# A change to a kernel

A Trainium2 kernel in Tile for eight cores. Each change is traced through the code before it is run; then its result is given, and at the end why.

## The inputs

From the reference program:

~~~python
kernel_name = 'mk_macaron_d1_jaxref_r4_9c28f5'
~~~

The reference program's inputs, by name, type and shape, before any split over the cores:

~~~text
L0_attn_x: bfloat16 [2, 2048, 256]
L0_attn_Wq: bfloat16 [256, 256]
L0_attn_Wk: bfloat16 [256, 256]
L0_attn_Wv: bfloat16 [256, 256]
L0_attn_bv: bfloat16 [256]
L0_attn_Wo: bfloat16 [256, 256]
L0_attn_bo: bfloat16 [256]
L0_ffn_W_fc: bfloat16 [1024, 256]
L0_ffn_W_proj: bfloat16 [256, 1024]
~~~

## The kernel

This version passes the check below.

~~~python
import ml_dtypes
import numpy as np
import concourse.bass as bass
from concourse import mybir
BF = mybir.dt.bfloat16
F32 = mybir.dt.float32
OP = mybir.AluOpType
ACT = mybir.ActivationFunctionType
AX = mybir.AxisListType
GB = 3
E = 256
NF = 1024
EPS = 1e-5
EXP_SCALE = 0.25
def input_shard_spec():
    return {}
def _spike_thresholds():
    beta, thr, steps = 0.9, 1.0, 5
    def count(y):
        m, n = 0.0, 0
        for _ in range(steps):
            reset = 1.0 if m > thr else 0.0
            m = beta * m + y - reset * thr
            n += 1 if m > thr else 0
        return n
    out = []
    for k in range(steps):
        lo, hi = 0.0, 4.0
        for _ in range(200):
            mid = 0.5 * (lo + hi)
            if count(mid) > k:
                hi = mid
            else:
                lo = mid
        out.append(float(lo))
    return out
def _rope_tables():
    h = np.arange(128) % 8
    inv = 1.0 / 10000.0 ** ((2 * h).astype(np.float64) / 16.0)
    tab = np.zeros((8, 128, 2, 2, 128), np.float32)
    for r in range(8):
        for hf in range(2):
            pos = 1024 * hf + 128 * r + np.arange(128)
            ang = (pos[None, :].astype(np.float32) * inv[:, None].astype(np.float32)).astype(np.float64)
            tab[r, :, hf, 0, :] = np.cos(ang)
            tab[r, :, hf, 1, :] = np.sin(ang)
    return tab.reshape(8 * 128, 512)
def kernel(tc, ins, outs):
    nc = tc.nc
    THR = _spike_thresholds()
    x_d, wq_d, wk_d, wv_d = ins["L0_attn_x"], ins["L0_attn_Wq"], ins["L0_attn_Wk"], ins["L0_attn_Wv"]
    bv_d, wo_d, bo_d = ins["L0_attn_bv"], ins["L0_attn_Wo"], ins["L0_attn_bo"]
    wfc_d, wpj_d = ins["L0_ffn_W_fc"], ins["L0_ffn_W_proj"]
    out_d = outs[0]
    rope_d = nc.inline_tensor(_rope_tables(), name="rope_tab")
    ident_d = nc.inline_tensor(np.eye(128).astype(ml_dtypes.bfloat16), name="ident_tab")
    pid = nc.sync.partition_id()
    import contextlib
    es = contextlib.ExitStack()
    with es:
        cst = es.enter_context(tc.tile_pool(name="cst", bufs=1))
        wk = es.enter_context(tc.tile_pool(name="wk", bufs=3))
        pp = es.enter_context(tc.tile_pool(name="pp", bufs=6))
        ps_s = es.enter_context(tc.tile_pool(name="ps_s", bufs=2, space=bass.MemoryType.PSUM))
        ps_a = es.enter_context(tc.tile_pool(name="ps_a", bufs=1, space=bass.MemoryType.PSUM))
        ps_m = es.enter_context(tc.tile_pool(name="ps_m", bufs=7 - 2 * GB, space=bass.MemoryType.PSUM))
        xs = {}
        for b in range(2):
            for hf in range(2):
                xs[b, hf] = cst.tile([128, E], BF, name=f"x_{b}_{hf}")
        def load_x(b, hf):
            nc.sync.dma_start(out=xs[b, hf][:], in_=x_d[b, bass.ds(pid * 128 + 1024 * hf, 128), :])
        ident = cst.tile([128, 128], BF, name="ident")
        wfc = cst.tile([128, 8, E], BF, name="wfc")
        wpj = cst.tile([128, 2, NF], BF, name="wpj")
        wqkv = cst.tile([128, 3, 2, E], BF, name="wqkv")
        rope = cst.tile([128, 2, 2, 128], F32, name="rope")
        wo = cst.tile([128, 2, E], BF, name="wo")
        bvr = cst.tile([1, E], BF, name="bvr")
        bo_t = cst.tile([128, E], BF, name="bo_t")
        bo10 = cst.tile([128, E], F32, name="bo10")
        x10 = {k: cst.tile([128, E], F32, name=f"x10_{k[0]}_{k[1]}") for k in xs}
        nc.scalar.dma_start(out=ident[:], in_=ident_d[:, :])
        nc.scalar.dma_start(out=wfc[:, 0:4, :], in_=wfc_d[0:512, :].rearrange("(t p) e -> p t e", p=128))
        nc.scalar.dma_start(out=wfc[:, 4:8, :], in_=wfc_d[512:1024, :].rearrange("(t p) e -> p t e", p=128))
        nc.scalar.dma_start(out=wpj[:], in_=wpj_d[:, :].rearrange("(t p) e -> p t e", p=128))
        load_x(0, 0)
        load_x(0, 1)
        for i, w in enumerate((wq_d, wk_d, wv_d)):
            nc.sync.dma_start(out=wqkv[:, i, :, :], in_=w[:, :].rearrange("(t p) e -> p t e", p=128))
        nc.sync.dma_start(
            out=rope[:].rearrange("p a b c -> p (a b c)"), in_=rope_d[bass.ds(pid * 128, 128), :]
        )
        nc.sync.dma_start(out=bvr[:], in_=bv_d[:].rearrange("(o e) -> o e", o=1))
        nc.sync.dma_start(out=wo[:], in_=wo_d[:, :].rearrange("(t p) e -> p t e", p=128))
        nc.sync.dma_start(out=bo_t[:], in_=bo_d[:].rearrange("(o e) -> o e", o=1).to_broadcast([128, E]))
        load_x(1, 0)
        load_x(1, 1)
        mhalf = cst.tile([128, 1], F32, name="mhalf")
        nc.gpsimd.memset(mhalf[:], -0.5)
        es.enter_context(tc.manual_schedule())
        full_cols = [0]
        tail = [False]
        LAST = (1, 1)
        qkr, vr, orv, gat = {}, {}, {}, {}
        for b in range(2):
            for hf in range(2):
                qkr[b, hf] = cst.tile([128, 8, 256], BF, name=f"qkr_{b}_{hf}")
                vr[b, hf] = cst.tile([16, 8, 2, 128], BF, name=f"vr_{b}_{hf}")
                if (b, hf) == LAST:
                    for n in range(2):
                        gat[b, hf, n] = cst.tile([64, 8, E], BF, name=f"gat_{b}_{hf}_{n}")
                else:
                    gat[b, hf, 0] = cst.tile([128, 8, E], BF, name=f"gat_{b}_{hf}")
                for c in range(2):
                    orv[b, hf, c] = cst.tile([128, 8, 32], F32, name=f"orv_{b}_{hf}_{c}")
        vaug = {}
        for b in range(2):
            for hf in range(2):
                vaug[b, hf] = cst.tile([128, 8, 2, 32], BF, name=f"vaug_{b}_{hf}")
                nc.gpsimd.memset(vaug[b, hf][:], 1.0)
        for k in qkr:
            nc.vector.memset(qkr[k][:], 0.0)
        shared = [t[:] for g in (qkr, vr, orv, gat) for t in g.values()]
        cc = es.enter_context(
            tc.collective(replica_groups=[list(range(8))], shared_outs=shared, sems=20)
        )
        sem_i = [0]
        def next_sem():
            s = cc.sems[sem_i[0]]
            sem_i[0] += 1
            return s
        front_mode = [0]
        def scratch(dt, cols):
            n = 2048 // (4 if dt == F32 else 2)
            if front_mode[0] is not None:
                front_mode[0] += 1
                if front_mode[0] % 3:
                    return ps_s.tile([128, GB * n], dt, tag="s", name="psb")
            return ps_m.tile([128, n], dt, tag="m", name="pm")
        accs = ps_a.tile([128, 2, 256], F32, tag="acc", name="accs")
        wfcT = cst.tile([128, 2, NF], BF, name="wfcT")
        wpjT = cst.tile([128, 8, E], BF, name="wpjT")
        wqk = cst.tile([128, 2, 2, 2, 128], BF, name="wqk")
        wv = cst.tile([128, 2, 2, 128], BF, name="wv")
        woT = cst.tile([128, 2, E], BF, name="woT")
        woc = cst.tile([128, 2, 2, 128], BF, name="woc")
        bv_t = cst.tile([128, 2], F32, name="bv_t")
        bvp = cst.tile([1, 2, 128], BF, name="bvp")
        one = cst.tile([1, 1], BF, name="one")
        def w_fc(hh):
            ps = scratch(BF, 1024)
            for eh in range(2):
                for f in range(4):
                    o = (eh * 4 + f) * 128
                    nc.tensor.transpose(ps[:, o : o + 128], wfc[:, 4 * hh + f, 128 * eh : 128 * eh + 128], ident[:])
            nc.scalar.copy(wfcT[:, 0, 512 * hh : 512 * hh + 512], ps[:, 0:512])
            nc.vector.tensor_copy(wfcT[:, 1, 512 * hh : 512 * hh + 512], ps[:, 512:1024])
        def w_pj(hh):
            ps = scratch(BF, 1024)
            for f in range(4):
                for dh in range(2):
                    o = (f * 2 + dh) * 128
                    ft = 4 * hh + f
                    nc.tensor.transpose(ps[:, o : o + 128], wpj[:, dh, 128 * ft : 128 * ft + 128], ident[:])
            src = ps[:, 0:1024].rearrange("p (t e) -> p t e", t=4)
            (nc.vector.tensor_copy if hh else nc.scalar.copy)(wpjT[:, 4 * hh : 4 * hh + 4, :], src)
        def w_qkv(i):
            ps = scratch(BF, 512)
            for eh in range(2):
                for hh in range(2):
                    o = (eh * 2 + hh) * 128
                    nc.tensor.transpose(ps[:, o : o + 128], wqkv[:, i, hh, 128 * eh : 128 * eh + 128], ident[:])
            for eh in range(2):
                src = ps[:, eh * 256 : eh * 256 + 256]
                if i < 2:
                    src = src.rearrange("p (S u h two) -> p two u S h", S=8, u=2, two=2)
                    for par in range(2):
                        nc.scalar.copy(wqk[:, i, eh, par, :].rearrange("p (u S h) -> p u S h", u=2, S=8), src[:, par])
                else:
                    nc.scalar.copy(
                        wv[:, eh, :, :].rearrange("p u (S d) -> p u S d", S=8),
                        src.rearrange("p (S u d) -> p u S d", S=8, u=2),
                    )
        def w_bv():
            nc.vector.memset(one[:], 1.0)
            nc.vector.tensor_copy(
                bvp[:].rearrange("p u (S d) -> p u S d", S=8), bvr[:].rearrange("p (S u d) -> p u S d", S=8, u=2)
            )
            ps = scratch(F32, 2)
            for u in range(2):
                nc.tensor.matmul(ps[:, u : u + 1], bvp[:, u, :], one[:], start=True, stop=True)
            nc.vector.tensor_copy(bv_t[:], ps[:, 0:2])
        def w_o():
            wov = wo[:].rearrange("p t (S u d) -> p t u S d", S=8, u=2)
            for t in range(2):
                nc.gpsimd.tensor_copy(woc[:, t, :, :].rearrange("p u (S d) -> p u S d", S=8), wov[:, t])
            yield 1
            ps = scratch(BF, 512)
            for u in range(2):
                for t in range(2):
                    o = (u * 2 + t) * 128
                    nc.tensor.transpose(ps[:, o : o + 128], woc[:, t, u, :], ident[:])
            nc.vector.tensor_copy(woT[:].rearrange("p u e -> p (u e)"), ps[:, 0:512])
        def layer_norm(src, p0, n, out, eps, slack):
            rows = slice(p0, p0 + n)
            st = wk.tile([128, 6], F32, tag="st", name="st")
            mv = wk.tile([128, 2], F32, tag="mv", name="mv")
            rs = wk.tile([128, 2], F32, tag="rs", name="rs")
            xn = wk.tile([128, E], BF, tag="xn", name="xn")
            xnT = wk.tile([128, 2, 128], BF, tag="xnT", name="xnT")
            nc.vector.bn_stats(st[rows], src[rows])
            nc.vector.bn_aggr(mv[rows], st[rows])
            nc.vector.tensor_scalar_add(rs[rows, 0:1], mv[rows, 1:2], eps)
            nc.gpsimd.tensor_tensor(rs[rows, 1:2], rs[rows, 0:1], mhalf[rows], op=OP.pow)
            yield 1.5 if slack else 1
            nc.vector.tensor_scalar(
                xn[rows], src[rows], scalar1=mv[rows, 0:1], scalar2=rs[rows, 1:2], op0=OP.subtract, op1=OP.mult
            )
            if slack and not tail[0]:
                yield 1
            pt = scratch(BF, 256)
            for eh in range(2):
                nc.tensor.transpose(
                    pt[:, 128 * eh : 128 * eh + n], xn[rows, 128 * eh : 128 * eh + 128], ident[rows, rows]
                )
            nc.vector.tensor_copy(
                xnT[:, :, 0:n], pt[:, 0:256].rearrange("p (a b) -> p a b", a=2)[:, :, 0:n]
            )
            out.append(xnT)
            yield 1
        def ffn(xnT, p0, n, resid, dst, idle):
            rows = slice(p0, p0 + n)
            h = wk.tile([128, 8, 128], BF, tag="h", name="h")
            r = wk.tile([128, 8, 128], BF, tag="r", name="r")
            for half in range(2):
                pf = scratch(F32, 512)
                for f4 in range(4):
                    ft = half * 4 + f4
                    for eh in range(2):
                        nc.tensor.matmul(
                            pf[:, f4 * n : f4 * n + n],
                            wfcT[:, eh, 128 * ft : 128 * ft + 128],
                            xnT[:, eh, 0:n],
                            start=eh == 0,
                            stop=eh == 1,
                        )
                full_cols[0] += 8 * n
                rr = r[:, half * 4 : half * 4 + 4, 0:n]
                hh = h[:, half * 4 : half * 4 + 4, 0:n]
                pv = pf[:, 0 : 4 * n].rearrange("p (a b) -> p a b", a=4)
                if idle or tail[0]:
                    nc.scalar.activation(rr, pv, ACT.Relu)
                    nc.vector.tensor_mul(hh, rr, rr)
                else:
                    nc.vector.tensor_scalar_max(rr, pv, 0.0)
                    nc.vector.tensor_mul(hh, rr, rr)
                yield 1
            if not (idle or tail[0]):
                yield 1
            py = scratch(F32, 512)
            for ft in range(8):
                nc.tensor.matmul(
                    py[rows, 0:E], h[:, ft, 0:n], wpjT[:, ft, :], start=ft == 0, stop=ft == 7
                )
                full_cols[0] += E
                if ft == 3 and not (idle or tail[0]):
                    yield -1
            cur = resid
            for t in THR:
                nc.vector.scalar_tensor_tensor(
                    dst[rows], py[rows, 0:E], t, cur[rows], op0=OP.is_gt, op1=OP.add
                )
                cur = dst
            yield 2.5
        x1s = {}
        def stage1(b, hf, front, vfront=False):
            x = xs[b, hf]
            x1 = cst.tile([128, E], F32, name=f"x1_{b}_{hf}")
            o = []
            yield from layer_norm(x, 0, 128, o, EPS, not front)
            yield from ffn(o[0], 0, 128, x10[b, hf], x1, front)
            yield from layer_norm(x1, 0, 128, o, 100.0 * EPS, not front)
            xnT = o[1]
            t1 = wk.tile([128, 2, 2, 128], BF, tag="t1", name="t1")
            t2 = wk.tile([128, 2, 2, 128], BF, tag="t2", name="t2")
            qks = wk.tile([128, 2, 2, 128], BF, tag="qks", name="qks")
            pt = scratch(F32, 512)
            full_cols[0] += 1024
            for par in range(2):
                for i in range(2):
                    c = (par * 2 + i) * 128
                    for eh in range(2):
                        nc.tensor.matmul(
                            pt[:, c : c + 128], wqk[:, i, eh, par, :], xnT[:, eh, :], start=eh == 0, stop=eh == 1
                        )
            for k, tt in enumerate((t1, t2)):
                tab = rope[:, hf, k, :].unsqueeze(1).to_broadcast([128, 4, 128])
                nc.vector.tensor_mul(
                    tt[:].rearrange("p a i t -> p (a i) t"), pt[:, 0:512].rearrange("p (a t) -> p a t", a=4), tab
                )
            nc.vector.tensor_sub(qks[:, 0], t1[:, 0], t2[:, 1])
            nc.vector.tensor_add(qks[:, 1], t1[:, 1], t2[:, 0])
            sem = next_sem()
            inc = 0
            for rep in range(2):
                for u in range(2):
                    g = 32 * (2 * rep + u)
                    inc += cc.remote_dma_broadcast_einops(
                        qkr[b, hf][g : g + 16, :, :],
                        qks[64 * u : 64 * u + 64, :, :, :].rearrange("p a i t -> p a (i t)"),
                        remote_sem=sem,
                        rearrange="R (S h) a f -> S (a h) R f",
                        sizes={"h": 8, "a": 2},
                    )
            yield 1
            pv = scratch(F32, 256)
            vs = wk.tile([128, 2, 128], BF, tag="vs", name="vs")
            for u in range(2):
                for eh in range(2):
                    nc.tensor.matmul(
                        pv[:, u * 128 : u * 128 + 128], wv[:, eh, u, :], xnT[:, eh, :], start=eh == 0, stop=eh == 1
                    )
            for u in range(2):
                if vfront:
                    nc.scalar.activation(
                        vs[:, u, :], pv[:, u * 128 : u * 128 + 128], ACT.Identity, bias=bv_t[:, u : u + 1]
                    )
                else:
                    nc.vector.tensor_scalar_add(vs[:, u, :], pv[:, u * 128 : u * 128 + 128], bv_t[:, u : u + 1])
            inc += cc.remote_dma_broadcast_einops(
                vr[b, hf][:], vs[:], remote_sem=sem, rearrange="R (S d) u f -> S d R u f"
            )
            cc.wait_inc(sem, inc, acquire=[qkr[b, hf][:], vr[b, hf][:]])
            nc.gpsimd.tensor_tensor(x1[:], x1[:], bo10[:], op=OP.add)
            x1s[b, hf] = x1
            yield 3
            pvt = scratch(BF, 256)
            for j in range(8):
                for u in range(2):
                    c = (j * 2 + u) * 16
                    nc.tensor.transpose(pvt[:, c : c + 16], vr[b, hf][0:16, j, u, :], ident[0:16, 0:16])
            nc.vector.tensor_copy(
                vaug[b, hf][:, :, :, 0:16], pvt[:, 0:256].rearrange("p (j u d) -> p j u d", j=8, u=2)
            )
        def stage2(b, hf, ns, idle):
            p0, m = 64 * ns[0], 64 * len(ns)
            onT = wk.tile([128, 2, 128], BF, tag="onT", name="onT")
            for k, n in enumerate(ns):
                ov = orv[b, hf, n][:].rearrange("p (a x) i -> p a x i", x=2)
                rd = wk.tile([128, 4, 32], F32, tag="rd", name="rd")
                nc.vector.reciprocal(rd[:], ov[:, :, 1, :])
                nc.vector.tensor_mul(
                    onT[:, :, 64 * k : 64 * k + 64].rearrange("p u (n i) -> p u n i", n=2),
                    ov[:, :, 0, :].rearrange("p (u n) i -> p u n i", u=2),
                    rd[:].rearrange("p (u n) i -> p u n i", u=2),
                )
                yield 1.5 if k + 1 < len(ns) else (1 if tail[0] else 2)
            rows = slice(p0, p0 + m)
            po = scratch(F32, 256)
            for u in range(2):
                nc.tensor.matmul(po[rows, 0:E], onT[:, u, 0:m], woT[:, u, :], start=u == 0, stop=u == 1)
            x2 = wk.tile([128, E], F32, tag="x2", name="x2")
            nc.vector.scalar_tensor_tensor(
                x2[rows], po[rows, 0:E], 10.0, x1s[b, hf][rows], op0=OP.mult, op1=OP.add
            )
            o = []
            yield from layer_norm(x2, p0, m, o, 100.0 * EPS, not idle)
            ot = wk.tile([128, E], BF, tag="ot", name="ot")
            yield from ffn(o[0], p0, m, x2, x2, idle)
            if idle or tail[0]:
                nc.scalar.mul(ot[rows], x2[rows], 0.1)
            else:
                nc.vector.tensor_scalar_mul(ot[rows], x2[rows], 0.1)
            sem = next_sem()
            key = (b, hf, ns[0])
            inc = cc.remote_dma_broadcast_einops(gat[key][:], ot[rows], remote_sem=sem, repeat="R p f -> S p R f")
            cc.wait_inc(sem, inc, acquire=[gat[key][:]])
            nc.sync.dma_start(
                out=out_d[b, 1024 * hf : 1024 * hf + 1024, :].rearrange("(R p) e -> p R e", p=128)[rows],
                in_=gat[key][:],
            )
        def unit_groups(hf):
            k0 = 8 * hf
            bank = {}
            for u in range(2):
                bank["A", u] = [(k0, u, 0, 0)]
                bank["B", u] = [(k0 + 1, u, 1, 0), (k0 + 7, u, 7, 448)]
                bank["C", u] = [(k0 + 2, u, 2, 0), (k0 + 6, u, 6, 384)]
                bank["D", u] = [(k0 + 3, u, 3, 0), (k0 + 5, u, 5, 320)]
                bank["E", u] = [(k0 + 4, u, 4, 0)]
            dg = [[("A", 0), ("A", 1), ("B", 0)], [("B", 1), ("C", 0), ("C", 1)], [("D", 0), ("D", 1)], [("E", 0), ("E", 1)]]
            groups = [([bank[k] for k in g], True) for g in dg]
            full = [[(kb, u, 0, 0)] for kb in range(8 * hf) for u in range(2)]
            groups += [(full[i : i + GB], False) for i in range(0, len(full), GB)]
            return groups
        KR = 32
        class Unit:
            def __init__(self, k, b, hf, n):
                self.b, self.hf, self.n = b, hf, n
                self.acc = accs[:, k % 2, :]
                self.groups = unit_groups(hf)
                self.first = {0: True, 1: True}
                self.left = [sum(it[1] == u for g, _ in self.groups for bk in g for it in bk) for u in range(2)]
        def scores(un, g, fill):
            sc = ps_s.tile([128, GB * 512], F32, tag="s", name="sc")
            for _ in range(fill):
                nc.tensor.matmul(sc[:, 0:512], ident[:], wfcT[:, 0, 0:512], start=True, stop=True)
            qt = qkr[un.b, un.hf]
            used = set()
            for bi, bank in enumerate(g):
                u = bank[0][1]
                rt = u if u not in used else u + 2
                used.add(rt)
                for kb, _, S0, off in bank:
                    o = bi * 512 + off
                    nc.tensor.matmul(
                        sc[:, o : o + 64 * (8 - S0)],
                        qkr[un.b, kb // 8][32 * rt : 32 * rt + KR, kb % 8, 128:256],
                        qt[32 * rt : 32 * rt + KR, S0:8, 64 * un.n : 64 * un.n + 64],
                        start=True,
                        stop=True,
                    )
            return sc
        def expo(un, g, diag, sc):
            P = pp.tile([128, GB, 512], BF, tag="P", name="P")
            nb = len(g)
            w = 256 if g[0][0][2] == 4 else 512
            nc.scalar.activation(
                P[:, 0:nb, 0:w],
                sc[:].rearrange("p (a c) -> p a c", a=GB)[:, 0:nb, 0:w],
                ACT.Exp,
                scale=EXP_SCALE,
            )
            if diag:
                def mask(v, c):
                    nc.gpsimd.affine_select(
                        out=v, in_=v, pattern=[[0, c], [1, 64]], compare_op=OP.is_ge,
                        fill=0.0, base=64 * un.n, channel_multiplier=-1,
                    )
                mask(P[:, 0:nb, 0:64], nb)
                offs = [(bi, bk[1][3]) for bi, bk in enumerate(g) if len(bk) > 1]
                while offs:
                    bi, o = offs.pop(0)
                    c = 1
                    while offs and offs[0] == (bi + c, o):
                        offs.pop(0)
                        c += 1
                    mask(P[:, bi : bi + c, o : o + 64], c)
            return P
        def pv(un, g, P):
            for bi, bank in enumerate(g):
                for kb, u, S0, off in bank:
                    nS = 8 - S0
                    Pv = P[:, bi, off : off + 64 * nS].rearrange("p (S nh i) -> p nh S i", nh=2, i=32)
                    un.left[u] -= 1
                    for nh in range(2):
                        q = (u * 2 + nh) * 32
                        nc.tensor.matmul(
                            un.acc[q : q + 32, 32 * S0 : 256],
                            vaug[un.b, kb // 8][:, kb % 8, u, :],
                            Pv[:, nh],
                            start=un.first[u],
                            stop=un.left[u] == 0,
                            tile_position=(0, q),
                        )
                    un.first[u] = False
        def send_acc(un):
            os_ = wk.tile([128, 256], F32, tag="os", name="os")
            nc.vector.tensor_copy(os_[:], un.acc)
            sem = next_sem()
            key = (un.b, un.hf, un.n)
            inc = cc.remote_dma_broadcast_einops(
                orv[key][:],
                os_[:].rearrange("p (S i) -> p S i", S=8),
                remote_sem=sem,
                rearrange="R (a d) S i -> S (R d) a i",
                sizes={"a": 8, "d": 16},
            )
            cc.wait_inc(sem, inc, acquire=[orv[key][:]])
        def w_o_job():
            yield from w_o()
        def warm(n):
            for _ in range(n):
                nc.tensor.matmul(
                    accs[:].rearrange("p a b -> p (a b)"), ident[:], wfcT[:, 0, 0:512], start=True, stop=True
                )
        ja = stage1(0, 0, True, True)
        jb = stage1(0, 1, True)
        next(ja)
        w_fc(0)
        w_fc(1)
        next(ja)
        nc.scalar.mul(x10[0, 0][:], xs[0, 0][:], 10.0)
        next(jb)
        next(ja)
        next(jb)
        next(ja)
        w_pj(0)
        w_pj(1)
        next(jb)
        next(ja)
        next(ja)
        w_qkv(0)
        w_qkv(1)
        nc.scalar.mul(x10[0, 1][:], xs[0, 1][:], 10.0)
        next(jb)
        w_qkv(2)
        warm(3)
        next(ja)
        w_bv()
        next(ja)
        nc.scalar.mul(bo10[:], bo_t[:], 10.0)
        nc.scalar.mul(x10[1, 0][:], xs[1, 0][:], 10.0)
        nc.scalar.mul(x10[1, 1][:], xs[1, 1][:], 10.0)
        next(ja)
        warm(4)
        for _ in ja:
            pass
        front_mode[0] = None
        order = [(0, 0, 0), (0, 0, 1), (0, 1, 0), (0, 1, 1), (1, 0, 0), (1, 0, 1), (1, 1, 0), (1, 1, 1)]
        units = [Unit(k, *o) for k, o in enumerate(order)]
        steps = [(un, gi) for un in units for gi in range(len(un.groups))]
        LAG = 3
        FILL = 700
        N = len(steps)
        starts = [
            (0, True, jb),
            (5, False, w_o_job()),
            (6, False, stage1(1, 0, False)),
            (14, False, stage1(1, 1, False)),
            (18, False, stage2(0, 0, [0, 1], False)),
            (31, False, stage2(0, 1, [0, 1], False)),
            (41, False, stage2(1, 0, [0, 1], False)),
            (51, False, stage2(1, 1, [0], False)),
        ]
        jobs = []
        scs, Ps = {}, {}
        def do_scores(i, fill=0):
            un, gi = steps[i]
            scs[i] = scores(un, un.groups[gi][0], fill)
        def do_pv(i):
            un, gi = steps[i]
            pv(un, un.groups[gi][0], Ps.pop(i))
            if gi == len(un.groups) - 1:
                send_acc(un)
        hold = [None]
        def run_jobs(i):
            used = False
            for job in list(jobs):
                ready, pe, gen = job
                if ready > i or (pe and (used or hold[0] not in (None, gen)) and not tail[0]):
                    continue
                used = used or pe
                try:
                    d = next(gen)
                    if pe:
                        hold[0] = gen if d < 0 else None
                    job[0] = i + int(abs(d))
                    job[1] = d == int(d)
                except StopIteration:
                    jobs.remove(job)
                    if pe:
                        hold[0] = None
        do_scores(0)
        for i in range(N):
            un, gi = steps[i]
            g, diag = un.groups[gi]
            if i + 1 < N:
                fill = 0
                if i >= 2:
                    fill = max(0, -(-(FILL - full_cols[0]) // 512))
                full_cols[0] = max(0, full_cols[0] + 512 * fill - FILL)
                do_scores(i + 1, fill)
            Ps[i] = expo(un, g, diag, scs.pop(i))
            if i >= LAG and i % 2:
                do_pv(i - LAG)
                do_pv(i - LAG + 1)
            while starts and starts[0][0] <= i:
                jobs.append([i, starts[0][1], starts.pop(0)[2]])
            run_jobs(i)
        for i in sorted(Ps):
            do_pv(i)
        front_mode[0] = 0
        tail[0] = True
        k = N
        last = [N + 3, False, stage2(1, 1, [1], True)]
        jobs.append(last)
        while jobs:
            run_jobs(k)
            k += 1
~~~

## The check

Each version is built for the chip and then run in the instruction-level simulator with its race detector on. The run must end, and the outputs must be finite and agree with the reference within bounds. A version can fail by a data race, a semaphore race, a deadlock, NaN or inf, wrong values, a read of memory that it has not written, or a refusal by the build. The simulator fills memory that was never written with NaN and refuses most reads of bytes that still belong to an earlier tile. Tile gives a tile its slot at its first write; tiles of one tag take their slots in the order in which the code first writes them, while other ready work may be reordered; a deadlock over slots is found when the kernel is built.

## Change 1, to the kernel above

~~~diff
--- before.py
+++ after.py
@@ -107,10 +107,7 @@
             for hf in range(2):
                 qkr[b, hf] = cst.tile([128, 8, 256], BF, name=f"qkr_{b}_{hf}")
                 vr[b, hf] = cst.tile([16, 8, 2, 128], BF, name=f"vr_{b}_{hf}")
-                if (b, hf) == LAST:
-                    for n in range(2):
-                        gat[b, hf, n] = cst.tile([64, 8, E], BF, name=f"gat_{b}_{hf}_{n}")
-                else:
+                if True:
                     gat[b, hf, 0] = cst.tile([128, 8, E], BF, name=f"gat_{b}_{hf}")
                 for c in range(2):
                     orv[b, hf, c] = cst.tile([128, 8, 32], F32, name=f"orv_{b}_{hf}_{c}")
@@ -343,7 +340,7 @@
             nc.vector.tensor_copy(
                 vaug[b, hf][:, :, :, 0:16], pvt[:, 0:256].rearrange("p (j u d) -> p j u d", j=8, u=2)
             )
-        def stage2(b, hf, ns, idle):
+        def stage2(b, hf, ns, idle, wait=1):
             p0, m = 64 * ns[0], 64 * len(ns)
             onT = wk.tile([128, 2, 128], BF, tag="onT", name="onT")
             for k, n in enumerate(ns):
@@ -355,7 +352,7 @@
                     ov[:, :, 0, :].rearrange("p (u n) i -> p u n i", u=2),
                     rd[:].rearrange("p (u n) i -> p u n i", u=2),
                 )
-                yield 1.5 if k + 1 < len(ns) else (1 if tail[0] else 2)
+                yield wait + 0.5 if k + 1 < len(ns) else (1 if tail[0] else 2)
             rows = slice(p0, p0 + m)
             po = scratch(F32, 256)
             for u in range(2):
@@ -490,14 +487,14 @@
         next(ja)
         w_fc(0)
         w_fc(1)
+        w_pj(0)
         next(ja)
         nc.scalar.mul(x10[0, 0][:], xs[0, 0][:], 10.0)
         next(jb)
         next(ja)
+        next(ja)
+        w_pj(1)
         next(jb)
-        next(ja)
-        w_pj(0)
-        w_pj(1)
         next(jb)
         next(ja)
         next(ja)
@@ -514,7 +511,7 @@
         nc.scalar.mul(x10[1, 0][:], xs[1, 0][:], 10.0)
         nc.scalar.mul(x10[1, 1][:], xs[1, 1][:], 10.0)
         next(ja)
-        warm(4)
+        warm(12)
         for _ in ja:
             pass
         front_mode[0] = None
@@ -522,7 +519,7 @@
         units = [Unit(k, *o) for k, o in enumerate(order)]
         steps = [(un, gi) for un in units for gi in range(len(un.groups))]
         LAG = 3
-        FILL = 700
+        FILL = 1000
         N = len(steps)
         starts = [
             (0, True, jb),
@@ -532,7 +529,7 @@
             (18, False, stage2(0, 0, [0, 1], False)),
             (31, False, stage2(0, 1, [0, 1], False)),
             (41, False, stage2(1, 0, [0, 1], False)),
-            (51, False, stage2(1, 1, [0], False)),
+            (52, False, stage2(1, 1, [0, 1], False, 6)),
         ]
         jobs = []
         scs, Ps = {}, {}
@@ -568,7 +565,7 @@
             g, diag = un.groups[gi]
             if i + 1 < N:
                 fill = 0
-                if i >= 2:
+                if True:
                     fill = max(0, -(-(FILL - full_cols[0]) // 512))
                 full_cols[0] = max(0, full_cols[0] + 512 * fill - FILL)
                 do_scores(i + 1, fill)
@@ -584,8 +581,6 @@
         front_mode[0] = 0
         tail[0] = True
         k = N
-        last = [N + 3, False, stage2(1, 1, [1], True)]
-        jobs.append(last)
         while jobs:
             run_jobs(k)
             k += 1
~~~

### Trace

1. The hunks, in order.
 - `gat` allocation: the LAST pair `gat[1,1,0]`, `gat[1,1,1]`, each [64,8,E], becomes one `gat[1,1,0]` of [128,8,E]. This touches SBUF in `cst` and the `shared` list.
 - `stage2` gains `wait=1`; its first yield becomes `wait + 0.5`.
 - Front sequence: `w_pj(0)` moves to just after `w_fc(1)`, `w_pj(1)` follows the fourth `next(ja)`, and that `next(ja)` precedes a `next(jb)`. This touches scratch rotation over tags "s" and "m", `wpjT`, and the `wk` tags.
 - `warm(4)` becomes `warm(12)`: the `accs` bank.
 - `FILL` 700 becomes 1000, and the guard `i >= 2` goes: bank 0 of `sc`.
 - `starts`: (51, stage2(1,1,[0])) becomes (52, stage2(1,1,[0,1], False, 6)).
 - The tail's separate stage2(1,1,[1]) job is removed.

2. `gat`. One old tile took 8*256*2 = 4096 bytes per partition, and there were two, so 8192. The new one takes 4096, so space shrinks. The readers use `key = (b, hf, ns[0])`, which for the new job is (1,1,0); that key exists. Key (1,1,1) of `gat` is not asked for, because the removed tail job was its only user. `ot[rows]` has rows 0:128, and the einops `"R p f -> S p R f"` then has p=128, matching [128,8,256]. The output DMA reads `gat[key][:]` with 128 partitions against `[rows]` = 0:128. The shapes agree, and all 128 rows of the last half are stored.

3. Semaphores. `next_sem()` is called by four stage1 jobs, eight `send_acc` calls and now four stage2 jobs: 16 of `sems=20`, where it was 17. Each index is used once, and every core traces the same order. No two increments share a wait.

4. Front sequence by hand. Name the front stage1 yields: a (stats), b (xnT), c and d (FFN halves), e (py and spikes), f, g (second norm), h (q, k), i (v).
 Before: ja a, w_fc twice, ja b, x10, jb a, ja c, jb b, ja d, w_pj twice, jb c, ja e, ja f.
 After: ja a, w_fc twice, w_pj(0), ja b, x10, jb a, ja c, ja d, w_pj(1), jb b, jb c, ja e, ja f.
 Both lists hold six ja and three jb advances, so every later `next` lands on the same yield as before.

5. Is `wpjT` complete before its first read? The first reader is ja e, `wpjT[:, ft, :]` for ft 0..7. `w_pj(0)` writes 0:4 and `w_pj(1)` writes 4:8; both stand earlier. jb e comes later still. `w_pj(0)` itself reads `wpj` and `ident`, both loaded by DMAs traced well before. x10[0,0] is still written between ja b and ja e.

6. Can the new scratch order deadlock? `front_mode` sends two of three tiles to tag "s" (2 slots) and one to tag "m" (1 slot). A cycle needs a scratch tile left open over a yield while a later one wants its slot. In front mode `ffn` has `idle` true, so the `yield -1` in the py loop is skipped; each `pf` is read by the Relu before its yield; `pt` in `layer_norm` is copied before its yield; `w_pj` copies before returning. Every scratch tile is therefore finished in code order before the next is first written, whichever slot it takes.

7. The `wk` tags have three slots. xnT first writes run ja1, jb1, ja2, then jb2; ja1's last reader is ja d, far ahead of jb2. `h` and `r` have ja and jb, at most two tiles at once. mv and rs, which cross yield a, have at most two live. No fourth writer waits on a reader behind it.

8. `warm(12)` adds eight matmuls with operands identical to the four before, each writing the whole of `accs` with `start=True`. They come before any `pv`, on the same engine, and the Trainium skill's PSUM page says PSUM writes land in issue order. Nothing reads `accs` until `send_acc`. Unit 0's first `pv` in each quadrant has `start=un.first[u]`, over columns 0:256 since bank A has S0=0, so the warm values are overwritten.

9. `FILL`. At loop entry ja has added 2048+2048+1024 = 5120 and jb 2048 through its two halves, so `full_cols` is 7168. At i=0 fill is max(0, negative) = 0 and 6168 remains; i=1 also gives 0. Removing the guard adds nothing there. Later fill is at most ceil(1000/512) = 2. Each fill writes `sc[:, 0:512]`, a full bank, and the real scores then overwrite their columns with `start=True`. For D the columns are 0:320 and 320:512; for E only 256 columns are read. No fill value reaches an exponent that is used.

10. Is `orv[1,1,1]` read before it is sent? Units have 4,4,10,10,4,4,10,10 groups, so N=56. Unit (1,1,0) ends at step 45, and its `send_acc` is traced at i=47 by `do_pv(i - LAG + 1)`. Unit (1,1,1) ends at step 55. At i=55 the calls are do_pv(52) and do_pv(53); 54 and 55 are left for `for i in sorted(Ps)`. The job enters at i=52 and reads only `orv[1,1,0]`, sent at 47. It yields 6.5, so ready = 52+6 = 58 and pe is False. The loop ends at 55, the final do_pv(55) traces the send with its `cc.wait_inc(sem, inc, acquire=[orv[key][:]])`, and only k=58 in the tail reads `orv[1,1,1]`. With the default wait of 1 it would have been read at 53, before any send; the 6 closes this.

11. The rest of that job runs with `tail[0]` true: it yields 1, then at 59 the `po` matmul. `onT` is held from 52 to 59; stage2(1,0) took its own at 41 and no later job takes one. `layer_norm` skips the slack yield, and `ffn` skips the split of py. All rows are 0:128, as in the other three pair jobs. x1s[1,1] was set by the job started at 14.

12. Could stage2(1,0) still hold the "m" slot when the tail starts? If it is suspended at `yield -1` at i=55, its ready is 56, and the `while jobs` loop resumes it before the new job's first scratch at 59. At 52 the new job does only vector work, so no slot is contested. `while jobs` ends, since each yield sets a finite ready and `not tail[0]` lifts the hold.

13. Weighing: the riskiest new access is the read of `orv[1,1,1]` in the merged job, and `job[0] = i + int(abs(d))` with d=6.5 puts it at 58, after the last `send_acc`. The moved `w_pj` calls stay ahead of ja e, and the single `gat` matches its key. No fault is found; the forecast is a pass.

Verdict before the run: it passes the check (chance of passing: 93 in 100).

### Result

The version passed the check.

## Why change 1 passed

A near version read memory that it had not written, or went out of bounds:

~~~text
concourse.bass_interp.WorkerFailure: Worker process crashed during simulation: 1 (exit code 1), 2 (exit code 1), 3 (exit code 1), 6 (exit code 1), 8 (exit code 1)
Worker 1 raised RuntimeError: Attempt to read data for sbuf tensor orv_1_1_1_169 (id: 43) accessed memory that's uninitialized
(The other workers' errors are in this exception's `raised`, and on stderr.)
~~~

From that version to this one:

~~~diff
--- before.py
+++ after.py
@@ -341,5 +341,5 @@
                 vaug[b, hf][:, :, :, 0:16], pvt[:, 0:256].rearrange("p (j u d) -> p j u d", j=8, u=2)
             )
-        def stage2(b, hf, ns, idle):
+        def stage2(b, hf, ns, idle, wait=1):
             p0, m = 64 * ns[0], 64 * len(ns)
             onT = wk.tile([128, 2, 128], BF, tag="onT", name="onT")
@@ -353,5 +353,5 @@
                     rd[:].rearrange("p (u n) i -> p u n i", u=2),
                 )
-                yield 1.5 if k + 1 < len(ns) else (1 if tail[0] else 2)
+                yield wait + 0.5 if k + 1 < len(ns) else (1 if tail[0] else 2)
             rows = slice(p0, p0 + m)
             po = scratch(F32, 256)
@@ -530,5 +530,5 @@
             (31, False, stage2(0, 1, [0, 1], False)),
             (41, False, stage2(1, 0, [0, 1], False)),
-            (52, False, stage2(1, 1, [0, 1], False)),
+            (52, False, stage2(1, 1, [0, 1], False, 6)),
         ]
         jobs = []
~~~

The merged job `stage2(1, 1, [0, 1], False, 6)` reads `orv[1, 1, 1]` in its second pass, and that buffer is filled only by the last unit's `send_acc`.

There are 56 steps, and unit (1,1,1) is steps 46 to 55. At i=55 the loop calls `do_pv(52)` and `do_pv(53)`; 54 and 55 wait for `for i in sorted(Ps)`, and `do_pv(55)` then traces the send and its `cc.wait_inc`.

By default that `cc.wait_inc` call executes nothing: it makes this core's later-traced reads and writes of the `acquire=` buffers wait for the count. A read traced earlier gets no wait.

`yield wait + 0.5` with 6 gives 6.5, so `job[0] = i + int(abs(d))` is 52 + 6 = 58, past the last send. With the near version's 1.5 the job resumes at 53, inside the loop. The message names exactly that tensor, `orv_1_1_1_169`, as uninitialized, and the differing lines change only this delay.

The trace in hindsight. The forecast was right. Step 10 decided it: it recounted 56 steps, put the read at 58, and said that the default wait would read at 53 "before any send", which the near version's message bears out. One sentence is false, without bearing on the verdict: step 3's "No two increments share a wait". Each `stage1` job sums the counts of five broadcasts, four of `qks` and one of `vs`, into `inc` on one `sem`, and a single `cc.wait_inc` covers them all; what holds is that no two `next_sem()` users share a semaphore. The result settles the doubts closed in steps 4 to 9 and 12 for this run: the moved `w_pj` calls, slot rotation, the extra `warm` and `FILL` matmuls, and the tail's slots cause no build deadlock and no wrong value. Step 12's suspension of stage2(1,0) at i=55 was a hypothesis, not a traced schedule. Timing on a chip is not run.

To carry over. When a job that consumes a collective's buffer is started earlier or merged, count the step at which its read is traced against the step at which the matching send and `cc.wait_inc` are traced, since only accesses traced later wait.
